# A change to a kernel

A Trainium2 kernel in raw Bass. Each change is traced through the code before it is run; then its result is given, and at the end why.

## The inputs

From the reference program:

~~~python
kernel_name = 'mk_macaron_d1_jaxref_r8_591c04'
~~~

The reference program's inputs, by name, type and shape:

~~~text
L0_attn_x: float32 [4, 512, 128]
L0_attn_Wa: float32 [128, 16]
L0_attn_ba: float32 [16]
L0_attn_We: float32 [128, 16]
L0_attn_be: float32 [16]
L0_attn_Wi: float32 [128, 128]
L0_attn_Wo: float32 [128, 128]
L0_attn_Wv: float32 [128, 128]
L0_attn_Wout: float32 [128, 128]
L0_attn_chi: float32 [16]
L0_attn_beta_p: float32 [16]
L0_attn_iv_p: float32 [16]
L0_attn_ov_p: float32 [16]
L0_ffn_gate_w: float32 [128, 8]
L0_ffn_Wg: float32 [8, 128, 256]
L0_ffn_Wu: float32 [8, 128, 256]
L0_ffn_Wd: float32 [8, 256, 128]
~~~

## The kernel

This version passes the check below. Parts that the changes do not touch are left out, as marked.

~~~python
import math
from contextlib import ExitStack
import concourse.bass as bass
from concourse import mybir
P = 128
F32 = mybir.dt.float32
F32R = mybir.dt.float32r
F16 = mybir.dt.float16
BF16 = mybir.dt.bfloat16
U32 = mybir.dt.uint32
I32 = mybir.dt.int32
ALU = mybir.AluOpType
ACT = mybir.ActivationFunctionType
AX = mybir.AxisListType
LOWEST = -3.0e38
LN_EPS = 1e-5
SUM_EPS = 1e-8
class Steps:
    def __init__(self, eng, sem, turn=0, per=0):
        self.eng, self.sem, self.before, self.n, self.per = eng, sem, turn * per, 0, per
    def did(self, ins):
        self.n += 1
        ins.then_inc(self.sem, 1)
    def settle(self):
        self.eng.wait_ge(self.sem, self.before + self.n)
    def end_turn(self):
        assert self.n == self.per, (self.n, self.per)
def macaron_block(nc, x_in, Wa, ba, We, be, Wi, Wo, Wv, Wout, chi, beta_p, iv_p, ov_p, gate_w, Wg, Wu, Wd, out):
    B, S, D = x_in.shape
    H = Wa.shape[1]
    DH = D // H
    E, _, I = Wg.shape
    K = max(1, int(S / E * 2))
    C = S // P
    CL = C // 2
    T = B * C
    BE = B * E
    MI = I // P
    G = 4
    HG = H // G
    PARTS = 4
    ROWS = PARTS * DH
    TILE = P // 2
    MAX_ROW = TILE - 1
    PAIRS = HG // 2
    VW = 32
    SCORE_SCALE = 1.0 / math.sqrt(DH)
    assert D == P and K == P and S == 512 and DH == 8 and H == 16 and MI == 2 and E == 8 and BE == 32
    with ExitStack() as ctx:
        def sb(name, shape, dt=F32):
            return ctx.enter_context(nc.sbuf_tensor(name, shape, dt))
        def sem(name):
            return ctx.enter_context(nc.semaphore(name))
        ident = sb("ident", [P, P])
        zeros = sb("zeros", [P, S], F16)
        token_row = sb("token_row", [P, S])
        ones_row = sb("ones_row", [1, 64])
        slot_row = sb("slot_row", [P, K], F16)
        earlier = sb("earlier", [P, P], F16)
        ones = sb("ones", [P, P], F16)
# ... lines 61 to 98 left out
        slot = sb("slot", [P, C, BE], F16)
# ... lines 100 to 115 left out
        q_stack, k_stack = stacks[:, 0], stacks[:, 1]
# ... lines 117 to 120 left out
        max_rows = sb("max_rows", [HG * C, 2, P], F32R)
        probs = sb("probs", [P, C, HG, S])
        pick = probs[:].rearrange("p k c s -> p (k c s)").bitcast(F16).rearrange("p (b c e s) -> p b c e s", b=B, c=C, e=E)
        heads_out = sb("heads_out", [P, 2, S])
        work = heads_out[0:2 * BE, :, 0:S // 2]
        den_a = sb("den_a", [P, C, HG])
        den_b = sb("den_b", [P, C, HG])
        den_r = sb("den_r", [P, C, HG])
        HEAD_COLS = DH + 2
        turned = sb("turned", [P, C, HG, HEAD_COLS])
        combined = sb("combined", [P, T, D])
        combinedT = xnT
        picked_hi, picked_lo = picked[:, 0], picked[:, 1]
# ... lines 134 to 141 left out
        parts_dram = nc.dram_tensor("parts_dram", [2, B, H, DH, PARTS, S], F32, kind="Internal").ap()
        k_rows_dram = nc.dram_tensor("k_rows_dram", [TILE - ROWS, G * PAIRS * S], F32, kind="Internal").ap()
        ps = ctx.enter_context(nc.psum_tensor("ps", [P, 8, 512], F32))
# ... lines 145 to 148 left out
        attention_consts = sem("attention_consts")
# ... lines 150 to 154 left out
        def by(n, name):
            return [sem(f"{name}{i}") for i in range(n)]
# ... lines 157 to 186 left out
        max_scores_ready = sem("max_scores_ready")
        max_taken = sem("max_taken")
        max_turned, max_rows_ready = sem("max_turned"), sem("max_rows_ready")
        scores_ready = sem("scores_ready")
        probs_ready = sem("probs_ready")
        probs_used = sem("probs_used")
        values_ready = sem("values_ready")
        heads_copied = sem("heads_copied")
        heads_turned = sem("heads_turned")
        heads_taken = sem("heads_taken")
        dens_summed, dens_ready, dens_inverted = sem("dens_summed"), sem("dens_ready"), sem("dens_inverted")
        dve_heads = sem("dve_heads")
        heads_normed = sem("heads_normed")
        combined_turned, combinedT_ready = sem("combined_turned"), sem("combinedT_ready")
        attention_out, x_attended = sem("attention_out"), sem("x_attended")
        MAX_RING = 4
        SCORE_BANKS = (4, 5, 7)
        RING = len(SCORE_BANKS)
# ... lines 205 to 208 left out
        MAX_UNITS = HG * C
        EXP_UNITS = C * HG
        STACK_DMAS = 2 * 2 * 16
        MAX_SLOT, HEADS_SLOT = 2, 11
        SLOTS = EXP_UNITS + 2
        def score_slot(u):
            return u + (u >= MAX_SLOT) + (u >= HEADS_SLOT - 1)
        def score_bank(slot):
            return SCORE_BANKS[slot % RING]
        def max_bank(u):
            return u % MAX_RING
        def exps_before(slot):
            back = slot - RING
            if back < 0:
                back += SLOTS
                return back - 2 - EXP_UNITS + 1
            return back - (back > MAX_SLOT) - (back > HEADS_SLOT) + 1
        def max_unit(u):
            return u // HG, (u + 1) % HG
        TURN_BANK, OUT_BANK = (0, 0, 0, 4), (1, 1, 1, 5)
        HEADS_AT, TURN_AT = 3, 4
        INVERT_AT = 13
        def after(i, o, per, more=0):
            return i * (2 * per) + (per * o + more)
        def pick_bank(n):
            return 2 + 2 * (n % 3)
        block = ctx.enter_context(nc.Block())
        @block.sync
        def _(sp):
# ... lines 238 to 240 left out
            def load_expert(l, e, u):
                sp.dma_start(w_gu[:, u:u + 1, 0, :], Wg.rearrange("e d i -> d e i")[:, bass.ds(e, 1), :]).then_inc(expert_loaded[l][u], 16)
                sp.dma_start(w_gu[:, u:u + 1, 1, :], Wu.rearrange("e d i -> d e i")[:, bass.ds(e, 1), :]).then_inc(expert_loaded[l][u], 16)
                sp.dma_start(wd_sb[:, u:u + 1], Wd.rearrange("e (m p) d -> p e m d", p=P)[:, bass.ds(e, 1)]).then_inc(expert_loaded[l][u], 16)
# ... lines 245 to 261 left out
            def load_experts(l):
                with sp.Fori(1, E // 2) as i:
                    for u in range(2):
                        sp.wait_ge(down_done[l], 2 * i + (u - 1))
                        load_expert(l, 2 * i + u, u)
            load_experts(0)
            def store_parts(b):
                for half, (parts, ready) in enumerate(((part_hi, qk_hi_ready), (part_lo, qk_lo_ready))):
                    for qk in range(2):
                        blocks = parts_dram[qk, b].rearrange("h d (m n) t -> m n (h d) t", m=2)
                        sp.wait_ge(ready, 2 * b + qk + 1)
                        twice = blocks[half] if qk == 0 else blocks[:, half]
                        sp.dma_start(twice.rearrange("n r t -> r n t"),
                                     parts[:, b % 2, qk, :].bitcast(F32).unsqueeze(1).broadcast_to([P, 2, S])).then_inc(parts_stored[b % 2][qk], 16)
            def load_stacks(b, g):
                for qk, stack in enumerate((q_stack, k_stack)):
                    rows = parts_dram[qk].rearrange("b (g pp jj) d a t -> g jj b (d a) pp t", g=G, pp=PAIRS)
                    for jj in range(2):
                        sp.dma_start(stack[TILE * jj:TILE * jj + ROWS, g].bitcast(F32),
                                     rows[g, jj, bass.ds(b, 1)].squeeze(0)).then_inc(stacks_loaded[g], 16)
            def load_max_rows(n, g):
                sp.wait_ge(max_rows_ready, n + 1)
                for jj in range(2):
                    row = q_stack[TILE * jj + MAX_ROW:TILE * jj + TILE, g]
                    sp.dma_start(row.bitcast(F32).rearrange("r pp (c t) -> r (pp c) t", c=C),
                                 max_rows[2 * C * jj:2 * C * (jj + 1), g % 2, :].bitcast(F32)).then_inc(max_rows_loaded[g], 16)
            sp.wait_ge(k_rows_stored, 32)
            sp.wait_ge(gate_up_done[0], 2 * MI * E)
# ... lines 290 to 306 left out
            with sp.Fori(0, B - 1) as b:
                for step in range(1, G + 1):
                    n = b * G + step
                    sp.wait_ge(scores_ready, n * EXP_UNITS + 1)
                    load_stacks(b + 1, (step + 3) % G)
                    load_max_rows(n + 1, (step + 1) % G)
# ... lines 313 to 323 left out
        def _(pool):
            for counter, start in head_starts:
                pool.sem_inc(counter, start)
            nc.gpsimd.memset(norm_eps[:], LN_EPS).then_inc(eps_made, 1)
            nc.gpsimd.memset(ident[:], 0.0).then_inc(pool_consts, 1)
            nc.gpsimd.memset(ones[:], 1.0).then_inc(pool_consts, 1)
            nc.gpsimd.memset(ones_row[:], 1.0).then_inc(ones_row_made, 1)
            pool.wait_ge(pool_consts, 1)
            nc.gpsimd.affine_select(out=ident[:], in_=ident[:], compare_op=ALU.not_equal, fill=1.0, base=0,
                                    pattern=[[-1, P]], channel_multiplier=1).then_inc(ident_made, 1)
            pool.wait_ge(pool_consts, 2)
            nc.gpsimd.affine_select(out=earlier[:], in_=ones[:], compare_op=ALU.is_gt, fill=0.0, base=0,
                                    pattern=[[1, P]], channel_multiplier=-1).then_inc(consts_made, 1)
            nc.gpsimd.iota(slot_row[:], pattern=[[1, K]], base=1, channel_multiplier=0,
                           allow_small_or_imprecise_dtypes=True).then_inc(consts_made, 1)
            nc.gpsimd.iota(token_row[:], pattern=[[1, S]], base=0, channel_multiplier=0,
                           allow_small_or_imprecise_dtypes=True).then_inc(consts_made, 1)
            nc.gpsimd.iota(row_i[:, 0:1], pattern=[[0, 1]], base=0, channel_multiplier=1).then_inc(consts_made, 1)
            nc.gpsimd.memset(zeros[:], 0.0).then_inc(consts_made, 1)
            nc.gpsimd.iota(facts[:, :, :, :, 0], pattern=[[0, C], [0, BE]], base=0, channel_multiplier=1,
                           allow_small_or_imprecise_dtypes=True).then_inc(consts_made, 1)
            nc.gpsimd.iota(facts[:, :, :, :, 1], pattern=[[P, C], [0, BE]], base=0, channel_multiplier=0,
                           allow_small_or_imprecise_dtypes=True).then_inc(consts_made, 1)
            def attention_constants():
                nc.gpsimd.memset(bias_row[:, 0:D], 0.0).then_inc(pool_consts, 1)
                nc.gpsimd.memset(v_ext[:], 0.0).then_inc(pool_consts, 1)
                pool.wait_ge(pool_consts, 4)
                nc.gpsimd.memset(v_ext[:, :, :, :, DH + 1:DH + 2], 1.0).then_inc(attention_consts, 1)
            def halves(l):
                for b in range(B):
                    t = slice(b * C, (b + 1) * C)
                    pool.wait_ge(xn_ready[2 * l], C * (b + 1))
                    nc.gpsimd.tensor_copy(xn_hi[:, t], xn[:, t]).then_inc(pool_halves[l], 1)
                    pool.wait_ge(pool_halves[l], b + 1)
                    nc.gpsimd.tensor_tensor(xn_lo[:, t], xn[:, t], xn_hi[:, t], ALU.subtract).then_inc(halves_ready[l], 1)
            def affinity_parts(l):
                parts = facts[:].rearrange("p (h cl) b e w -> p cl h (b e) w", cl=CL)
                aff = affinity[:].rearrange("p cl h b e -> p cl h (b e)")
                rest = residue[:].rearrange("p n cl h b e -> p n cl h (b e)")
                pool.wait_ge(affinity_ready[l], 1)
                sources = (aff, rest[:, 0], rest[:, 1])
                done = 0
                for n in range(3):
                    for cl in range(CL):
                        last = nc.gpsimd.tensor_copy(parts[:, cl, :, :, 2 + n], sources[n][:, cl])
                        last.then_inc(pool_facts[l] if n < 2 else facts_ready[l], 1)
                    if n < 2:
                        done += CL
                        pool.wait_ge(pool_facts[l], done)
                        for cl in range(CL):
                            nc.gpsimd.tensor_tensor(rest[:, n, cl], sources[n][:, cl], parts[:, cl, :, :, 2 + n], ALU.subtract).then_inc(pool_facts[l], 1)
                        done += CL
                        pool.wait_ge(pool_facts[l], done)
            def split_weights(l):
                def split(i, o):
                    u = o % 2
                    pool.wait_ge(w_hi_ready[l], after(i, o, 1, 1))
                    nc.gpsimd.tensor_tensor(w_lo[:, u].rearrange("p k i -> p (k i)"), w_gu[:, u].rearrange("p k i -> p (k i)"),
                                            w_hi[:, u].rearrange("p k i -> p (k i)").bitcast(F32), ALU.subtract).then_inc(w_lo_ready[l], 1)
                split(0, 0)
                split(0, 1)
                with pool.Fori(0, E // 2 - 1) as i:
                    for o in (2, 3):
                        split(i, o)
            halves(0)
            affinity_parts(0)
            split_weights(0)
            attention_constants()
            pool.wait_ge(attention_consts, 1)
            pool.wait_ge(gates_ready, 2)
            def extend_values(b, g):
                heads = slice(g * HG, (g + 1) * HG)
                ex = expression[:, bass.ds(b * C, C), heads].unsqueeze(3)
                v = vae[:, bass.ds(b * C, C), g * HG * DH:(g + 1) * HG * DH].rearrange("p c (j d) -> p c j d", d=DH)
                nc.gpsimd.tensor_tensor(v_ext[:, g, :, :, 0:DH], v, ex.broadcast_to([P, C, HG, DH]), ALU.mult).then_inc(values_ready, 1)
                nc.gpsimd.tensor_copy(v_ext[:, g, :, :, DH:DH + 1], ex).then_inc(values_ready, 1)
            def sum_dens(b, g):
                n = b * G + g
                pool.wait_ge(heads_taken, n + 1)
                zw = z_weight[:, bass.ds(b * C, C), g * HG:(g + 1) * HG]
                nc.gpsimd.tensor_tensor(den_a[:], turned[:, :, :, DH + 1], zw, ALU.mult).then_inc(dens_summed, 1)
                pool.wait_ge(dens_summed, n + 1)
                nc.gpsimd.tensor_tensor(den_b[:], turned[:, :, :, DH], den_a[:], ALU.add).then_inc(dens_ready, 1)
            def norm_heads(b, g):
                pool.wait_ge(dens_inverted, b * G + (g + 1))
                dst = combined[:, bass.ds(b * C, C), g * HG * DH:(g + 1) * HG * DH].rearrange("p c (j d) -> p c j d", j=HG)
                nc.gpsimd.tensor_tensor(dst, turned[:, :, :, 0:DH], den_r[:].unsqueeze(3).broadcast_to([P, C, HG, DH]),
                                        ALU.mult).then_inc(heads_normed, 1)
            for g in range(G):
                extend_values(0, g)
            with pool.Fori(0, B - 1) as b:
                for g in range(G):
                    sum_dens(b, g)
                    pool.wait_ge(probs_used, b * (C * G) + (C * g + 2 * C))
                    extend_values(b + 1, g)
                    norm_heads(b, g)
# ... lines 420 to 426 left out
        def _(act):
            def root(n, b):
                t = slice(b * C, (b + 1) * C)
                act.wait_ge(var_ready[n], C * (b + 1))
                nc.scalar.activation(std[:, t], mean_var[:, t, 1], ACT.Sqrt, bias=norm_eps[:]).then_inc(std_ready[n], 1)
            def copy_xnT(n, b):
                act.wait_ge(xn_turned[n], b + 1)
                nc.scalar.copy(xnT[:, b, :], ps[:, b, :]).then_inc(xnT_ready[n], 1)
            def rotation():
                act.wait_ge(attn_weights_loaded, 16 * 12)
                nc.scalar.activation(hp[:, 0:3], head_params[:, 0:3], ACT.Exp, scale=-1.0).then_inc(act_rot, 1)
                nc.scalar.activation(hp[:, 3:4], head_params[:, 3:4], ACT.Tanh).then_inc(act_rot, 1)
                act.wait_ge(rot_ready, 1)
                nc.scalar.activation(hp[:, 10:12], hp[:, 8:10], ACT.Sin).then_inc(act_rot, 1)
            def round_weights(l, i, o):
                u = o % 2
                act.wait_ge(expert_loaded[l][u], 48 * i + 48 * (o // 2) + 48)
                if o > 1:
                    act.wait_ge(gate_up_done[l], after(i, o, 2 * MI, -2 * MI))
                nc.scalar.copy(w_hi[:, u].rearrange("p k i -> p (k i)"), w_gu[:, u].rearrange("p k i -> p (k i)")).then_inc(w_hi_ready[l], 1)
            def route(l):
                act.wait_ge(shifted_ready[l], 1)
# ... lines 449 to 459 left out
            def experts(l):
                def silus(i, o):
                    for m in range(MI):
                        act.wait_ge(gate_up_done[l], after(i, o, 2 * MI, 2 * m + 1))
                        act.wait_ge(hidden_ready[l], after(i, o, MI, m + 1))
                        nc.scalar.activation(silu[:, m, :], ps[:, 4 + 2 * m, :], ACT.Silu).then_inc(silu_ready[l], 1)
                def copy_down(i, o):
                    act.wait_ge(down_done[l], after(i, o, 1, 1))
                    nc.scalar.copy(down_out[:], ps[:, 6, :]).then_inc(down_copied[l], 1)
                silus(0, 0)
                with act.Fori(0, E // 2 - 1) as i:
# ... lines 471 to 488 left out
            def copy_qk_hi(b):
                for qk in range(2):
                    act.wait_ge(qk_projected, 2 * b + qk + 1)
                    if b >= 2:
                        act.wait_ge(parts_stored[b % 2][qk], 32 * (b // 2))
                    nc.scalar.copy(part_hi[:, b % 2, qk, :], ps[:, 4 + qk, :]).then_inc(qk_hi_ready, 1)
            def copy_max_rows(n, slot):
                act.wait_ge(max_turned, n + 1)
                nc.scalar.copy(max_rows[:, slot, :], ps[0:HG * C, score_bank(MAX_SLOT), 0:P]).then_inc(max_rows_ready, 1)
            root(1, 0)
            copy_xnT(1, 0)
            root(1, 1)
# ... lines 501 to 511 left out
            nc.scalar.activation(gate_exp, vae[:, :, D:], ACT.Exp, scale=-1.0).then_inc(gate_exp_ready, 1)
            def copy_heads(n, slot):
                act.wait_ge(probs_used, n * C + 2 * C)
                act.wait_ge(heads_turned, n + 1)
                nc.scalar.copy(heads_out[:, slot, :], ps[:, 6, :]).then_inc(heads_copied, 1)
            def take_heads(n):
                act.wait_ge(heads_turned, n + 3)
                act.wait_ge(heads_normed, n + 1)
                heads = ps[:, score_bank(HEADS_SLOT), :].rearrange("p (c j w) -> p c j w", c=C, j=HG)
                nc.scalar.copy(turned[:], heads[:, :, :, 0:HEAD_COLS]).then_inc(heads_taken, 1)
            def attend(b, step, has_before, has_next):
                n, g = b * G + step, step % G
                for u in range(EXP_UNITS):
                    act.wait_ge(scores_ready, n * EXP_UNITS + (u + 2))
                    if u % HG == 0:
                        act.wait_ge(probs_used, n * C + (u // HG + 1))
                    nc.scalar.activation(probs[:, u // HG, u % HG, :], ps[:, score_bank(score_slot(u)), :],
                                         ACT.Exp, scale=SCORE_SCALE).then_inc(probs_ready, 1)
                    if u == MAX_SLOT - 1 and has_next:
                        copy_max_rows(n + 1, (g + 1) % 2)
                    if u == HEADS_SLOT - 2 and has_before:
                        take_heads(n - 1)
                    if u == HEADS_AT and has_before:
                        copy_heads(n - 1, (g - 1) % 2)
            attend(0, 0, False, True)
# ... lines 537 to 552 left out
        def _(dve):
            def norm_stats(n, b, steps):
                tiles = range(b * C, (b + 1) * C)
                for t in tiles:
                    steps.did(nc.vector.bn_stats(out=stats[:, t, :], in_=x[:, t, :]))
                steps.settle()
                for t in tiles:
                    nc.vector.bn_aggr(out=mean_var[:, t, :], in_=stats[:, t, :]).then_inc(var_ready[n], 1)
            def norm_apply(n, b, steps):
                t0 = slice(b * C, (b + 1) * C)
                dve.wait_ge(std_ready[n], b + 1)
                steps.did(nc.vector.reciprocal(rstd[:, t0], std[:, t0]))
                steps.settle()
                for t in range(b * C, (b + 1) * C):
                    nc.vector.tensor_scalar(xn[:, t, :], x[:, t, :], mean_var[:, t, 0:1], rstd[:, t:t + 1],
                                            ALU.subtract, ALU.mult).then_inc(xn_ready[n], 1)
            def rotation_angles(steps):
# ... lines 570 to 573 left out
                for s in range(2):
                    nc.vector.tensor_copy(swapped[:, :, s], straight[:, :, 1 - s]).then_inc(swap_ready, 1)
                steps.did(nc.vector.tensor_scalar(row_i[:, 1:2], row_i[:, 0:1], 4, None, ALU.bitwise_and))
                dve.wait_ge(act_rot, 2)
# ... lines 578 to 586 left out
                steps.settle()
                nc.vector.tensor_scalar(hp[:, 9:10], hp[:, 7:8], math.pi / 2, None, ALU.add).then_inc(rot_ready, 1)
            def rotation_rows(steps):
                steps.did(nc.vector.tensor_tensor(hp[:, 12:13], hp[:, 5:6], hp[:, 6:7], ALU.mult))
# ... lines 591 to 671 left out
                def make_place(i, o):
                    u = o % 2
                    dve.wait_ge(scatter_done[l], after(i, o, 1, 1))
                    for b in range(B):
                        nc.vector.tensor_scalar(place[:, u, b, :], token_row[:], indexT[:, b, bass.ds(2 * i + o, 1)], None,
                                                ALU.is_equal).then_inc(place_ready[l], 1)
                def gate_times_up(i, o):
                    u = o % 2
                    for m in range(MI):
                        dve.wait_ge(silu_ready[l], after(i, o, MI, m + 1))
                        dve.wait_ge(gate_up_done[l], after(i, o, 2 * MI, 2 * m + 2))
                        nc.vector.tensor_tensor(hidden[:, u, m, :], silu[:, m, :], ps[:, 5 - m, :], ALU.mult).then_inc(hidden_ready[l], 1)
                def weigh(i, o, before=True):
                    u = o % 2
                    dve.wait_ge(down_turned[l], after(i, o, 1, 1))
                    if before:
                        dve.wait_ge(scatter_ready[l], after(i, o, 2))
                    nc.vector.tensor_tensor(weighted[:], ps[:, 7, :].rearrange("p (b d) -> p b d", b=B),
                                            gateT[:, :, bass.ds(2 * i + o, 1)].broadcast_to([P, B, D]), ALU.mult).then_inc(weighted_ready[l], 1)
                    dve.wait_ge(weighted_ready[l], after(i, o, 1, 2))
                    dve.wait_ge(scatter_done[l], after(i, o, 1, 1))
                    nc.vector.tensor_copy(wy_hi[:, u], weighted[:]).then_inc(scatter_ready[l], 1)
                    dve.wait_ge(scatter_ready[l], after(i, o, 2, 1))
                    nc.vector.tensor_tensor(wy_lo[:, u], weighted[:], wy_hi[:, u].bitcast(F32), ALU.subtract).then_inc(scatter_ready[l], 1)
# ... lines 696 to 707 left out
            def add_moe(l, b):
                dve.wait_ge(moe_turned[l], b + 1)
                xs = x[:, b * C:(b + 1) * C, :].rearrange("p c d -> p (c d)")
                nc.vector.tensor_tensor(xs, xs, ps[:, 4 + b, :], ALU.add).then_inc(x_added[l], 1)
            def take_max(n, step, u):
                g = step % G
                qt, j = max_unit(u)
                dve.wait_ge(max_scores_ready, n * MAX_UNITS + (u + 1))
                col = 2 * (j % 2) + j // 2
                nc.vector.tensor_reduce(neg_max[:, g, col, qt:qt + 1], ps[:, max_bank(u), :], AX.X, ALU.max, negate=True).then_inc(max_taken, 1)
            def take_maxima(n, units):
                for u in units:
                    take_max(n, n, u)
# ... lines 721 to 729 left out
            def split_qk_lo(b):
                for qk in range(2):
                    dve.wait_ge(qk_hi_ready, 2 * b + qk + 1)
                    if b >= 2:
                        dve.wait_ge(parts_stored[b % 2][qk], 32 * (b // 2))
                    nc.vector.tensor_tensor(part_lo[:, b % 2, qk, :], ps[:, 4 + qk, :], part_hi[:, b % 2, qk, :].bitcast(F32),
                                            ALU.subtract).then_inc(qk_lo_ready, 1)
            def add_bias(b):
                for w in range(2):
                    n = 2 * b + w
                    dve.wait_ge(vae_projected, n + 1)
                    nc.vector.tensor_tensor(vae[:, 2 * n:2 * n + 2, :], ps[:, 6 + w, 0:2 * (D + 2 * H)].rearrange("p (t f) -> p t f", t=2),
                                            bias_row[:].unsqueeze(1).broadcast_to([P, 2, D + 2 * H]), ALU.add).then_inc(vae_ready, 1)
# ... lines 743 to 750 left out
                if b == B - 2:
                    split_qk_lo(0)
            norm_apply(1, B - 1, steps)
            dve.wait_ge(attention_consts, 1)
            add_bias(0)
            split_qk_lo(1)
            add_bias(1)
# ... lines 758 to 764 left out
            dve.wait_ge(gate_exp_ready, 1)
            nc.vector.tensor_scalar(gate_one, gate_exp, 1.0, None, ALU.add).then_inc(gate_one_ready, 1)
            dve.wait_ge(gate_one_ready, 1)
            nc.vector.reciprocal(expression[:], gate_one[:, :, H:]).then_inc(gates_ready, 1)
            nc.vector.tensor_scalar(z_weight[:], gate_one[:, :, 0:H], SUM_EPS, None, ALU.mult).then_inc(gates_ready, 1)
            dve.wait_ge(gates_ready, 2)
            def invert_dens(n):
                dve.wait_ge(dens_ready, n + 1)
                nc.vector.reciprocal(den_r[:], den_b[:]).then_inc(dens_inverted, 1)
            def norm_heads(b, g, steps):
                n = b * G + g
                dve.wait_ge(heads_turned, n + 3)
                o = ps[:, score_bank(HEADS_SLOT), :].rearrange("p (c j w) -> p c j w", c=C, j=HG)
                zw = z_weight[:, bass.ds(b * C, C), g * HG:(g + 1) * HG]
                steps.did(nc.vector.tensor_tensor(den_a[:], o[:, :, :, DH + 1], zw, ALU.mult))
                steps.settle()
                steps.did(nc.vector.tensor_tensor(den_b[:], o[:, :, :, DH], den_a[:], ALU.add))
                steps.settle()
                steps.did(nc.vector.reciprocal(den_r[:], den_b[:]))
                steps.settle()
                dst = combined[:, bass.ds(b * C, C), g * HG * DH:(g + 1) * HG * DH].rearrange("p c (j d) -> p c j d", j=HG)
                nc.vector.tensor_tensor(dst, o[:, :, :, 0:DH], den_r[:].unsqueeze(3).broadcast_to([P, C, HG, DH]),
                                        ALU.mult).then_inc(heads_normed, 1)
            def attend(b, step):
                n = b * G + step
                for u in range(MAX_UNITS):
                    take_max(n + 2, step + 2, u)
                    if u == INVERT_AT and step > 0:
                        invert_dens(n - 1)
# ... lines 794 to 797 left out
            def copy_combined(b):
                dve.wait_ge(combined_turned, b + 1)
                nc.vector.tensor_copy(combinedT[:, b, :], ps[:, TURN_BANK[b], :]).then_inc(combinedT_ready, 1)
            def add_attention(b):
                dve.wait_ge(attention_out, b + 1)
                xs = x[:, b * C:(b + 1) * C, :].rearrange("p c d -> p (c d)")
                nc.vector.tensor_tensor(xs, xs, ps[:, OUT_BANK[b], :], ALU.add).then_inc(x_attended, 1)
                dve.wait_ge(x_attended, b + 1)
                norm_stats(2, b, norm_steps)
# ... lines 807 to 830 left out
        def _(pe):
            def chunk(c):
                return slice(c * P, (c + 1) * P)
            def turn_xn(n, b):
                for c in range(C):
                    pe.wait_ge(xn_ready[n], C * b + c + 1)
                    last = nc.tensor.transpose(ps[:, b, chunk(c)], xn[:, C * b + c, :], ident[:])
                last.then_inc(xn_turned[n], 1)
            def logits(l, b):
                pe.wait_ge(xnT_ready[2 * l], b + 1)
                for c in range(C):
                    col = ((c % CL * 2 + c // CL) * B + b) * E
                    last = nc.tensor.matmul(ps[:, 4, col:col + E], xnT[:, b, chunk(c)], gate_sb[:], start=True, stop=True)
                last.then_inc(logits_ready[l], 1)
# ... lines 845 to 891 left out
                    def product(bank, k, cols):
                        nc.tensor.matmul(ps[:, bank, :], w_hi[:, u, k, cols], tokens_hi, start=True, stop=False)
                        nc.tensor.matmul(ps[:, bank, :], w_hi[:, u, k, cols], tokens_lo, start=False, stop=False)
                        nc.tensor.matmul(ps[:, bank, :], w_lo[:, u, k, cols], tokens_hi, start=False, stop=True).then_inc(gate_up_done[l], 1)
# ... lines 896 to 903 left out
                def down(i, o):
                    u = o % 2
                    pe.wait_ge(hidden_ready[l], after(i, o, MI, 2 * MI))
                    for m in range(MI):
                        last = nc.tensor.matmul(ps[:, 6, :], wd_sb[:, u, m, :], hidden[:, u, m, :], start=(m == 0), stop=(m == MI - 1))
                    last.then_inc(down_done[l], 1)
                def turn_down(i, o):
                    pe.wait_ge(down_copied[l], after(i, o, 1, 1))
                    pe.wait_ge(weighted_ready[l], after(i, o, 1, 1))
                    for b in range(B):
                        last = nc.tensor.transpose(ps[:, 7, chunk(b)], down_out[:, chunk(b)], ident[:])
                    last.then_inc(down_turned[l], 1)
                def scatter(i, o, final):
                    u = o % 2
                    pe.wait_ge(place_ready[l], after(i, o, B, B))
                    pe.wait_ge(scatter_ready[l], after(i, o, 2, 2))
                    for b in range(B):
                        nc.tensor.matmul(ps[:, b, :], wy_hi[:, u, b, :], place[:, u, b, :], start=False, stop=False, skip_group_check=True)
                        last = nc.tensor.matmul(ps[:, b, :], wy_lo[:, u, b, :], place[:, u, b, :], start=False, stop=final, skip_group_check=True)
                        if final:
                            last.then_inc(scattered[l], 1)
                    if not final:
                        last.then_inc(scatter_done[l], 1)
# ... lines 927 to 958 left out
            def project_qk(b):
                pe.wait_ge(xnT_ready[1], b + 1)
                if b == 0:
                    pe.wait_ge(x_added[0], 2)
                for qk, w in enumerate((wi_sb, wo_sb)):
                    if b > 0:
                        pe.wait_ge(qk_lo_ready, 2 * (b - 1) + qk + 1)
                    nc.tensor.matmul(ps[:, 4 + qk, :], w[:], xnT[:, b, :], start=True, stop=True).then_inc(qk_projected, 1)
            def project_vae(b):
                pe.wait_ge(xnT_ready[1], b + 1)
                if b == 0:
                    pe.wait_ge(x_added[0], B)
                for w in range(2):
                    if b > 0:
                        pe.wait_ge(vae_ready, 2 * (b - 1) + w + 1)
                    if b == 3 and w == 1:
                        pe.wait_ge(max_rows_ready, 1)
                    for c in range(2):
                        f = slice(c * (D + 2 * H), (c + 1) * (D + 2 * H))
                        last = nc.tensor.matmul(ps[:, 6 + w, f], xnT[:, b, chunk(2 * w + c)], wvae_sb[:], start=True, stop=True)
                    last.then_inc(vae_projected, 1)
# ... lines 980 to 989 left out
            def max_scores(n, step, u):
                g = step % G
                qt, j = max_unit(u)
                rows, pp = slice(TILE * (j % 2), TILE * (j % 2) + MAX_ROW), j // 2
                pe.wait_ge(max_taken, n * MAX_UNITS + (u + 1))
                nc.tensor.matmul(ps[:, max_bank(u), :], q_stack[rows, g, pp, chunk(qt)], k_stack[rows, g, pp, :],
                                 start=True, stop=True).then_inc(max_scores_ready, 1)
            def turn_max(n, g, step=None):
                pe.wait_ge(max_taken, n * MAX_UNITS + (MAX_UNITS + MAX_RING))
                if step is not None:
                    pe.wait_ge(probs_ready, (n - 1) * EXP_UNITS + (exps_before(MAX_SLOT) + RING))
                of_heads = neg_max[:, g].rearrange("p h c -> p (h c)")
                nc.tensor.transpose(ps[0:HG * C, score_bank(MAX_SLOT), 0:P], of_heads, ident[:]).then_inc(max_turned, 1)
            def scores(n, step, u, has_before, has_next):
                g, c, j = step % G, u // HG, u % HG
                slot = score_slot(u)
                if slot - RING == MAX_SLOT and has_next:
                    pe.wait_ge(max_rows_ready, n + 2)
                elif slot - RING == HEADS_SLOT and has_before:
                    pe.wait_ge(heads_taken, n)
                else:
                    pe.wait_ge(probs_ready, n * EXP_UNITS + (exps_before(slot) + RING))
                rows, pp = slice(TILE * (j % 2), TILE * (j % 2) + TILE), j // 2
                nc.tensor.matmul(ps[:, score_bank(slot), :], k_stack[rows, g, pp, chunk(c)], q_stack[rows, g, pp, :],
                                 start=True, stop=True).then_inc(scores_ready, 1)
            def products(n, g, c):
                pe.wait_ge(probs_ready, n * EXP_UNITS + (HG * c + HG + RING))
                if c == 0:
                    pe.wait_ge(values_ready, 2 * n + 2)
                    pe.wait_ge(heads_copied, n + 1)
                for j in range(HG):
                    last = nc.tensor.matmul(ps[32 * j:32 * j + 32, 6, :], v_ext[:, g, c, j, :], probs[:, c, j, :],
                                            start=(c == 0), stop=(c == C - 1))
                last.then_inc(probs_used, 1)
            def turn_heads(n, g, exps):
                pe.wait_ge(heads_copied, n + 2)
                pe.wait_ge(probs_ready, exps + RING)
                for qt in range(C):
                    last = nc.tensor.transpose(ps[:, score_bank(HEADS_SLOT), chunk(qt)], heads_out[:, g % 2, chunk(qt)], ident[:])
                last.then_inc(heads_turned, 1)
            def attend(b, step, first=False, last_batch=False):
                g, n = step % G, b * G + step
                pe.wait_ge(max_rows_loaded[g], (b + step // G) * 32 + 32)
                has_max = not last_batch or step < 2
                if has_max:
                    pe.wait_ge(stacks_loaded[(g + 2) % G], (b + (step + 2) // G) * STACK_DMAS + STACK_DMAS)
                has_next = not last_batch or step < G - 1
                for k in range(MAX_UNITS // 2):
                    scores(n, step, 2 * k, not first, has_next)
                    if has_max:
                        max_scores(n + 2, step + 2, 2 * k)
                    scores(n, step, 2 * k + 1, not first, has_next)
                    if has_max:
                        max_scores(n + 2, step + 2, 2 * k + 1)
                    if k == 0 and has_next:
                        turn_max(n + 1, (g + 1) % G, step)
                    if last_batch and step > 1:
                        done = 2 * (step - 2) + k // 4
                        if k % 4 == 0 and done < B - 1:
                            turn_combined(done)
                        if k % 4 == 2 and done < B - 1:
                            project_out(done)
                    if k == 1 and not first:
                        products(n - 1, (g - 1) % G, C - 1)
                    if k in (3, 5, 7):
                        products(n, g, k // 2 - 1)
                    if not first and k == TURN_AT:
                        turn_heads(n - 1, g - 1, n * EXP_UNITS + exps_before(HEADS_SLOT))
            def first_maxima(n, units):
                pe.wait_ge(stacks_loaded[n], STACK_DMAS)
                for u in units:
                    max_scores(n, n, u)
# ... lines 1062 to 1068 left out
            first_maxima(1, range(MAX_UNITS // 2))
            project_vae(3)
            first_maxima(1, range(MAX_UNITS // 2, MAX_UNITS))
            pe.wait_ge(vae_ready, 2 * B)
            pe.wait_ge(qk_lo_ready, 2 * B)
            attend(0, 0, first=True)
            with pe.Fori(0, B - 1) as b:
                for step in range(1, G + 1):
                    attend(b, step)
            def turn_combined(b):
                pe.wait_ge(heads_normed, G * (b + 1) + 1)
                if 0 < b < B - 1:
                    pe.wait_ge(combinedT_ready, b)
                for c in range(C):
                    last = nc.tensor.transpose(ps[:, TURN_BANK[b], chunk(c)], combined[:, C * b + c, :], ident[:])
                last.then_inc(combined_turned, 1)
            def project_out(b):
                pe.wait_ge(combinedT_ready, b + 1)
                if 0 < b < B - 1:
                    pe.wait_ge(x_attended, b)
                for c in range(C):
                    last = nc.tensor.matmul(ps[:, OUT_BANK[b], chunk(c)], combinedT[:, b, chunk(c)], w_rot[:], start=True, stop=True)
                last.then_inc(attention_out, 1)
            for step in range(1, G):
                attend(B - 1, step, last_batch=True)
            products(B * G - 1, G - 1, C - 1)
            turn_heads(B * G - 1, G - 1, B * G * EXP_UNITS)
            turn_xn(2, 0)
            turn_combined(3)
            project_out(3)
# ... lines 1099 to 1108 left out
_INS = ["L0_attn_x", "L0_attn_Wa", "L0_attn_ba", "L0_attn_We", "L0_attn_be", "L0_attn_Wi", "L0_attn_Wo", "L0_attn_Wv",
        "L0_attn_Wout", "L0_attn_chi", "L0_attn_beta_p", "L0_attn_iv_p", "L0_attn_ov_p", "L0_ffn_gate_w", "L0_ffn_Wg",
        "L0_ffn_Wu", "L0_ffn_Wd"]
_OUTS = [((4, 512, 128), "float32")]
def kernel(**inputs):
# ... lines 1114 to 1119 left out
    for name in _INS:
        a = _np.ascontiguousarray(inputs[name])
        arrays[f"in_{name}_dram"] = a
        args.append(nc.dram_tensor(f"in_{name}_dram", a.shape, _mybir.dt.from_np(a.dtype), kind="ExternalInput").ap())
    for i, (shape, dtype) in enumerate(_OUTS):
        dt = _mybir.dt.from_np(_np.dtype(dtype))
        args.append(nc.dram_tensor(f"out_{i}_dram", shape, dt, kind="ExternalOutput").ap())
# ... lines 1127 to 1131 left out
~~~

## The check

Each version is built for the chip and then run in the instruction-level simulator with its race detector on. The run must end, and the outputs must be finite and agree with the reference within bounds. A version can fail by a data race, a semaphore race, a deadlock, NaN or inf, wrong values, a read of memory that it has not written, or a refusal by the build. The simulator fills memory that was never written with NaN and refuses most reads of bytes that still belong to an earlier tile. The race detector takes semaphore waits and drains, with what follows from them, as order. Queue order serves between TensorE's matmuls and transposes, except in the row-tile case below; on another engine it does not order a compute instruction's write after an earlier compute instruction's read, whatever the distance. It also counts as data races, when nothing orders them, two engines on one PSUM bank and 32-partition quadrant, reads included; two matmuls from different row tiles of one tiling mode into one bank and quadrant; and two Pool instructions in which different Q7 cores both read or both write the same 16 partitions, the cores being counted from each operand's start partition. A wait on an engine's compute instruction covers its earlier compute instructions. Most reads of SBUF or PSUM bytes last written under another tensor's name are refused, padding included.

## Change 1, to the kernel above

~~~diff
--- before.py
+++ after.py
@@ -54,6 +54,7 @@
         ident = sb("ident", [P, P])
         zeros = sb("zeros", [P, S], F16)
         token_row = sb("token_row", [P, S])
+        used_first = sb("used_first", [P, P])
         ones_row = sb("ones_row", [1, 64])
         slot_row = sb("slot_row", [P, K], F16)
         earlier = sb("earlier", [P, P], F16)
@@ -127,6 +128,7 @@
         den_b = sb("den_b", [P, C, HG])
         den_r = sb("den_r", [P, C, HG])
         HEAD_COLS = DH + 2
+        TURNED = C * HG * HEAD_COLS
         turned = sb("turned", [P, C, HG, HEAD_COLS])
         combined = sb("combined", [P, T, D])
         combinedT = xnT
@@ -209,24 +211,16 @@
         MAX_UNITS = HG * C
         EXP_UNITS = C * HG
         STACK_DMAS = 2 * 2 * 16
-        MAX_SLOT, HEADS_SLOT = 2, 11
-        SLOTS = EXP_UNITS + 2
-        def score_slot(u):
-            return u + (u >= MAX_SLOT) + (u >= HEADS_SLOT - 1)
-        def score_bank(slot):
-            return SCORE_BANKS[slot % RING]
+        def score_bank(step, u):
+            return SCORE_BANKS[(EXP_UNITS * step + u) % RING]
         def max_bank(u):
             return u % MAX_RING
-        def exps_before(slot):
-            back = slot - RING
-            if back < 0:
-                back += SLOTS
-                return back - 2 - EXP_UNITS + 1
-            return back - (back > MAX_SLOT) - (back > HEADS_SLOT) + 1
+        def exps_before(n, step, u):
+            return n * EXP_UNITS + (u + 1 + (RING - 1 if step == 1 and u == 0 else 0))
         def max_unit(u):
             return u // HG, (u + 1) % HG
         TURN_BANK, OUT_BANK = (0, 0, 0, 4), (1, 1, 1, 5)
-        HEADS_AT, TURN_AT = 3, 4
+        HEADS_AT, TURN_AT, TAKE_AT = 3, 2, 5
         INVERT_AT = 13
         def after(i, o, per, more=0):
             return i * (2 * per) + (per * o + more)
@@ -347,6 +341,10 @@
             def attention_constants():
                 nc.gpsimd.memset(bias_row[:, 0:D], 0.0).then_inc(pool_consts, 1)
                 nc.gpsimd.memset(v_ext[:], 0.0).then_inc(pool_consts, 1)
+                straight = ident[:].rearrange("p (j w) -> p j w", j=HG)
+                used = HG * HEAD_COLS
+                for at, columns in ((slice(0, used), straight[:, :, 0:HEAD_COLS]), (slice(used, P), straight[:, :, HEAD_COLS:])):
+                    nc.gpsimd.tensor_copy(used_first[:, at].rearrange("p (j w) -> p j w", j=HG), columns).then_inc(attention_consts, 1)
                 pool.wait_ge(pool_consts, 4)
                 nc.gpsimd.memset(v_ext[:, :, :, :, DH + 1:DH + 2], 1.0).then_inc(attention_consts, 1)
             def halves(l):
@@ -389,7 +387,7 @@
             affinity_parts(0)
             split_weights(0)
             attention_constants()
-            pool.wait_ge(attention_consts, 1)
+            pool.wait_ge(attention_consts, 3)
             pool.wait_ge(gates_ready, 2)
             def extend_values(b, g):
                 heads = slice(g * HG, (g + 1) * HG)
@@ -494,7 +492,7 @@
                     nc.scalar.copy(part_hi[:, b % 2, qk, :], ps[:, 4 + qk, :]).then_inc(qk_hi_ready, 1)
             def copy_max_rows(n, slot):
                 act.wait_ge(max_turned, n + 1)
-                nc.scalar.copy(max_rows[:, slot, :], ps[0:HG * C, score_bank(MAX_SLOT), 0:P]).then_inc(max_rows_ready, 1)
+                nc.scalar.copy(max_rows[:, slot, :], ps[0:HG * C, 6, 2 * P:3 * P]).then_inc(max_rows_ready, 1)
             root(1, 0)
             copy_xnT(1, 0)
             root(1, 1)
@@ -517,20 +515,20 @@
             def take_heads(n):
                 act.wait_ge(heads_turned, n + 3)
                 act.wait_ge(heads_normed, n + 1)
-                heads = ps[:, score_bank(HEADS_SLOT), :].rearrange("p (c j w) -> p c j w", c=C, j=HG)
-                nc.scalar.copy(turned[:], heads[:, :, :, 0:HEAD_COLS]).then_inc(heads_taken, 1)
+                heads = ps[:, 6, 0:TURNED].rearrange("p (c j w) -> p c j w", c=C, j=HG)
+                nc.scalar.copy(turned[:], heads).then_inc(heads_taken, 1)
             def attend(b, step, has_before, has_next):
                 n, g = b * G + step, step % G
                 for u in range(EXP_UNITS):
                     act.wait_ge(scores_ready, n * EXP_UNITS + (u + 2))
                     if u % HG == 0:
                         act.wait_ge(probs_used, n * C + (u // HG + 1))
-                    nc.scalar.activation(probs[:, u // HG, u % HG, :], ps[:, score_bank(score_slot(u)), :],
+                    nc.scalar.activation(probs[:, u // HG, u % HG, :], ps[:, score_bank(step, u), :],
                                          ACT.Exp, scale=SCORE_SCALE).then_inc(probs_ready, 1)
-                    if u == MAX_SLOT - 1 and has_next:
+                    if u == TAKE_AT and has_before:
+                        take_heads(n - 1)
+                    if u == TAKE_AT and has_next:
                         copy_max_rows(n + 1, (g + 1) % 2)
-                    if u == HEADS_SLOT - 2 and has_before:
-                        take_heads(n - 1)
                     if u == HEADS_AT and has_before:
                         copy_heads(n - 1, (g - 1) % 2)
             attend(0, 0, False, True)
@@ -751,7 +749,7 @@
                 if b == B - 2:
                     split_qk_lo(0)
             norm_apply(1, B - 1, steps)
-            dve.wait_ge(attention_consts, 1)
+            dve.wait_ge(attention_consts, 3)
             add_bias(0)
             split_qk_lo(1)
             add_bias(1)
@@ -774,7 +772,7 @@
             def norm_heads(b, g, steps):
                 n = b * G + g
                 dve.wait_ge(heads_turned, n + 3)
-                o = ps[:, score_bank(HEADS_SLOT), :].rearrange("p (c j w) -> p c j w", c=C, j=HG)
+                o = ps[:, 6, 0:TURNED].rearrange("p (c j w) -> p c j w", c=C, j=HG)
                 zw = z_weight[:, bass.ds(b * C, C), g * HG:(g + 1) * HG]
                 steps.did(nc.vector.tensor_tensor(den_a[:], o[:, :, :, DH + 1], zw, ALU.mult))
                 steps.settle()
@@ -971,7 +969,7 @@
                 for w in range(2):
                     if b > 0:
                         pe.wait_ge(vae_ready, 2 * (b - 1) + w + 1)
-                    if b == 3 and w == 1:
+                    if b == 3 and w == 0:
                         pe.wait_ge(max_rows_ready, 1)
                     for c in range(2):
                         f = slice(c * (D + 2 * H), (c + 1) * (D + 2 * H))
@@ -994,38 +992,35 @@
                 pe.wait_ge(max_taken, n * MAX_UNITS + (u + 1))
                 nc.tensor.matmul(ps[:, max_bank(u), :], q_stack[rows, g, pp, chunk(qt)], k_stack[rows, g, pp, :],
                                  start=True, stop=True).then_inc(max_scores_ready, 1)
-            def turn_max(n, g, step=None):
+            def turn_max(n, g, copied=None):
                 pe.wait_ge(max_taken, n * MAX_UNITS + (MAX_UNITS + MAX_RING))
-                if step is not None:
-                    pe.wait_ge(probs_ready, (n - 1) * EXP_UNITS + (exps_before(MAX_SLOT) + RING))
+                if copied is not None:
+                    pe.wait_ge(heads_copied, copied)
                 of_heads = neg_max[:, g].rearrange("p h c -> p (h c)")
-                nc.tensor.transpose(ps[0:HG * C, score_bank(MAX_SLOT), 0:P], of_heads, ident[:]).then_inc(max_turned, 1)
-            def scores(n, step, u, has_before, has_next):
+                nc.tensor.transpose(ps[0:HG * C, 6, 2 * P:3 * P], of_heads, ident[:]).then_inc(max_turned, 1)
+            def scores(n, step, u):
                 g, c, j = step % G, u // HG, u % HG
-                slot = score_slot(u)
-                if slot - RING == MAX_SLOT and has_next:
-                    pe.wait_ge(max_rows_ready, n + 2)
-                elif slot - RING == HEADS_SLOT and has_before:
-                    pe.wait_ge(heads_taken, n)
-                else:
-                    pe.wait_ge(probs_ready, n * EXP_UNITS + (exps_before(slot) + RING))
+                pe.wait_ge(probs_ready, exps_before(n, step, u))
                 rows, pp = slice(TILE * (j % 2), TILE * (j % 2) + TILE), j // 2
-                nc.tensor.matmul(ps[:, score_bank(slot), :], k_stack[rows, g, pp, chunk(c)], q_stack[rows, g, pp, :],
+                nc.tensor.matmul(ps[:, score_bank(step, u), :], k_stack[rows, g, pp, chunk(c)], q_stack[rows, g, pp, :],
                                  start=True, stop=True).then_inc(scores_ready, 1)
-            def products(n, g, c):
+            def products(n, g, c, first=False, has_next=True):
                 pe.wait_ge(probs_ready, n * EXP_UNITS + (HG * c + HG + RING))
                 if c == 0:
                     pe.wait_ge(values_ready, 2 * n + 2)
-                    pe.wait_ge(heads_copied, n + 1)
+                    if not first:
+                        pe.wait_ge(heads_taken, n)
+                    if has_next:
+                        pe.wait_ge(max_rows_ready, n + 2)
                 for j in range(HG):
                     last = nc.tensor.matmul(ps[32 * j:32 * j + 32, 6, :], v_ext[:, g, c, j, :], probs[:, c, j, :],
                                             start=(c == 0), stop=(c == C - 1))
                 last.then_inc(probs_used, 1)
-            def turn_heads(n, g, exps):
+            def turn_heads(n, g):
                 pe.wait_ge(heads_copied, n + 2)
-                pe.wait_ge(probs_ready, exps + RING)
                 for qt in range(C):
-                    last = nc.tensor.transpose(ps[:, score_bank(HEADS_SLOT), chunk(qt)], heads_out[:, g % 2, chunk(qt)], ident[:])
+                    at = HG * HEAD_COLS * qt
+                    last = nc.tensor.transpose(ps[:, 6, at:at + P], heads_out[:, g % 2, chunk(qt)], used_first[:])
                 last.then_inc(heads_turned, 1)
             def attend(b, step, first=False, last_batch=False):
                 g, n = step % G, b * G + step
@@ -1035,26 +1030,26 @@
                     pe.wait_ge(stacks_loaded[(g + 2) % G], (b + (step + 2) // G) * STACK_DMAS + STACK_DMAS)
                 has_next = not last_batch or step < G - 1
                 for k in range(MAX_UNITS // 2):
-                    scores(n, step, 2 * k, not first, has_next)
+                    scores(n, step, 2 * k)
                     if has_max:
                         max_scores(n + 2, step + 2, 2 * k)
-                    scores(n, step, 2 * k + 1, not first, has_next)
+                    scores(n, step, 2 * k + 1)
                     if has_max:
                         max_scores(n + 2, step + 2, 2 * k + 1)
-                    if k == 0 and has_next:
-                        turn_max(n + 1, (g + 1) % G, step)
+                    if k == TURN_AT and has_next:
+                        turn_max(n + 1, (g + 1) % G, None if first else n + 1)
+                    if k == TURN_AT and not first:
+                        turn_heads(n - 1, g - 1)
                     if last_batch and step > 1:
                         done = 2 * (step - 2) + k // 4
-                        if k % 4 == 0 and done < B - 1:
+                        if k % 4 == 1 and done < B - 1:
                             turn_combined(done)
-                        if k % 4 == 2 and done < B - 1:
+                        if k % 4 == 3 and done < B - 1:
                             project_out(done)
                     if k == 1 and not first:
                         products(n - 1, (g - 1) % G, C - 1)
                     if k in (3, 5, 7):
-                        products(n, g, k // 2 - 1)
-                    if not first and k == TURN_AT:
-                        turn_heads(n - 1, g - 1, n * EXP_UNITS + exps_before(HEADS_SLOT))
+                        products(n, g, k // 2 - 1, first, has_next)
             def first_maxima(n, units):
                 pe.wait_ge(stacks_loaded[n], STACK_DMAS)
                 for u in units:
@@ -1069,6 +1064,7 @@
             first_maxima(1, range(MAX_UNITS // 2))
             project_vae(3)
             first_maxima(1, range(MAX_UNITS // 2, MAX_UNITS))
+            pe.wait_ge(attention_consts, 3)
             pe.wait_ge(vae_ready, 2 * B)
             pe.wait_ge(qk_lo_ready, 2 * B)
             attend(0, 0, first=True)
@@ -1077,7 +1073,9 @@
                     attend(b, step)
             def turn_combined(b):
                 pe.wait_ge(heads_normed, G * (b + 1) + 1)
-                if 0 < b < B - 1:
+                if b == 0:
+                    pe.wait_ge(max_taken, B * G * MAX_UNITS + MAX_RING)
+                elif b < B - 1:
                     pe.wait_ge(combinedT_ready, b)
                 for c in range(C):
                     last = nc.tensor.transpose(ps[:, TURN_BANK[b], chunk(c)], combined[:, C * b + c, :], ident[:])
@@ -1092,7 +1090,7 @@
             for step in range(1, G):
                 attend(B - 1, step, last_batch=True)
             products(B * G - 1, G - 1, C - 1)
-            turn_heads(B * G - 1, G - 1, B * G * EXP_UNITS)
+            turn_heads(B * G - 1, G - 1)
             turn_xn(2, 0)
             turn_combined(3)
             project_out(3)
~~~

### Trace

1. The hunks, in order.
 - SBUF: `used_first` [128,128] F32 (512 B per partition) and `TURNED = C*HG*HEAD_COLS` = 160.
 - Slots go; `score_bank(step,u)`, `exps_before(n,step,u)`, `TURN_AT` 2 and `TAKE_AT` 5 come in.
 - Pool: two copies fill `used_first`; `attention_consts` reaches 3; Pool and DVE wait for 3.
 - ACT: `copy_max_rows` reads bank 6 columns 256:384, `take_heads` bank 6 columns 0:160, both after exp u=5.
 - DVE `norm_heads` reads bank 6.
 - `project_vae(3)` waits for `max_rows_ready` at w=0.
 - PE: `turn_max`, `scores`, `products` and `turn_heads` get new banks and waits; `attend` is reordered; it waits for `attention_consts` 3; `turn_combined(0)` waits on `max_taken`.

2. `used_first`. `used` = 4*10 = 40. The views are [128,4,10] and [128,4,22], and both sides match. Column 10j+w copies `ident` column 32j+w. Who orders the read of `ident`? `pool.wait_ge(pool_halves[l], b + 1)` in `halves(0)` waits on Pool work later than the affine_select, so it covers it. All operands start at partition 0, so each core stays on its own partitions. PE reads it after `pe.wait_ge(attention_consts, 3)`. The increments are 2 copies + 1 memset = 3, so each wait for 3 needs them all.

3. Permuted transpose. The Trainium skill gives the PE transpose as `in.T @ identity`, so output column 10j+w receives heads row 32j+w. For qt=0..3 the outputs are columns 0:128, 40:168, 80:208 and 120:248. Does a later transpose spoil earlier useful columns? qt=1 starts at 40, just past qt=0's useful 0:40, and likewise onward; useful data ends at 160. Would an overlap accumulate? Before the change the same call wrote over scores left in bank 7 by start=True matmuls and came out right, so it overwrites. The last column, 247, lies below 256, where the maxima start.

4. Accumulation in bank 6. The Trainium skill says a first matmul clears the written bits of its whole bank and quadrants. Does `turn_max` or `turn_heads` fall inside an open products group? Chunks 0,1,2 run at k=3,5,7, and chunk 3 at k=1 of the next step. Both transposes run at k=2, after chunk 3 and before the next chunk 0. No group is open.

5. Head starts, inferred from waits, as their table is left out: `probs_ready` 3, `scores_ready` 1 (the last exp waits for 257 with 256 scores), `probs_used` 4, `heads_copied` 1, `heads_turned` 2, `heads_normed` 1, `max_taken` 4, `heads_taken` and `max_rows_ready` 0.

6. Score banks. The start index is 0,1,2,0,1 for steps 0..4. Step 4 ends at 79%3 = 1 and the next trip's step 1 starts at 16%3 = 1: the same bank. `exps_before` adds 2 there, giving n*16+3, so all n*16 earlier exps are done. Then u=1 (index 2) needs previous u=13 and waits through u=14; u=2 (index 0) needs u=14 and waits through u=15; u=3 needs the new u=0 and has it. Other transitions are continuous: step 0 ends on 0, step 1 begins on 1. ACT uses the same step. With the head start of 1, exp u=15 does not need the next score, so the stricter wait makes no cycle.

7. Bank 6 between engines, attend n=5. Products(4,3) at k=1 raise `probs_used` to 24; `copy_heads(4)` after u=3 waits for 4*4+8 = 24. PE at k=2 waits `heads_copied` 6 (1+5), so ACT's read has ended before `turn_max`. `turn_heads(4)` waits for 6 too. ACT after u=5 runs `take_heads(4)`, waiting `heads_turned` 7 (2+5), and only then `copy_max_rows(6)`, waiting `max_turned` 7. So no ACT read overlaps a transpose. At k=3 products(5,0) waits `heads_taken` 5 and `max_rows_ready` 7, both reads. The dropped `heads_copied` wait is covered by the one in `turn_heads`.
 First trip: no heads; products(0,0) waits `max_rows_ready` 2. Last: n=15 has no maxima and waits only for heads. DVE reads the final heads after `heads_turned` 18.

8. Does that wait chain deadlock? Scores 0..5 are issued before k=2's transposes, needing exps through u=2; `copy_heads` follows u=3. Scores 6 and 7 need exps through u=4. `take_heads(4)` needs norm_heads(3), fed by DVE's `invert_dens(3)` in attend(4), whose maxima and turned heads come from PE's attend(4). All are earlier.

9. Startup. `turn_max(0,0)` moves from bank 7 to 6; its call is in left-out lines. Before, it needed add_bias(2) w=1 finished; w=0 is earlier on the same DVE queue, so the same wait covers bank 6. The wait in `project_vae(3)` moves to w=0. The turn already had to precede that call, because the old w=1 wait sat inside it, and add_bias(3) could not precede the maxima. `attend(0,0)` follows `vae_ready` 8, so bank 6 is free.

10. Last batch. Turning combined(0) at k=1 now precedes `turn_max`, whose wait had protected banks 0 and 1. The new wait is 256+4 = 260, exactly all maxima. In attend(15), `project_out(2)` stands before products(15,0) at k=3. Could left-out DVE inversions block it? Printed old order put project_out(0) before turn_heads(13), and project_out(2) before the old `heads_taken` wait at u=12; inversions legal then still find their work earlier now. Those DVE lines are left out, so that rests on this reasoning.
 After the loop, bank 4 for turn_combined(3): the removed `exps + RING` wait was 259, and products(15,3) waits 240+12+4+3 = 259. Closed.
 Second-layer use of bank 6 follows turn_combined(3), which waits `heads_normed` 17, the DVE's last read.

11. Shapes and space. `heads` is [128,4,4,10], equal to `turned`; DVE takes one PSUM input. The SBUF growth is 512 B; the total cannot be formed.

12. No fault follows from the printed lines. The riskiest access is products chunk 0 overwriting bank 6 while ACT reads heads or maxima; the waits on `heads_taken` n and `max_rows_ready` n+2 close it. The residual risk is in unseen head starts and DVE order. The forecast is a pass.

Verdict before the run: it passes the check (chance of passing: 88 in 100).

### Result

The version passed the check. It also gave the right result on a Trainium2 chip.

## Why change 1 passed

A near version failed with a data race:

~~~text
PsumBankConflict: PSUM bank conflict (core 0): PE WRITE(ps) and the earlier DVE READ(ps) both use PSUM bank 0, partitions 0-31, and nothing orders them: the earlier instruction is DVE instruction #550 and engine PE is only synchronized with DVE instructions through #549.
Prior Instruction I-2479 : DVE TensorReduce wait:S[max_scores_ready]>=253 out=[dt.float32@neg_max_set+59:[[64, 128], [1, 1]]] in=[dt.float32@ps_set:[[4096, 128], [1, 512]]] op=AluOpType.max axis=AxisListType.X negate=True  update:S[max_taken]++1
[cut]
~~~

From that version to this one:

~~~diff
--- before.py
+++ after.py
@@ -1043,7 +1043,7 @@
                     if last_batch and step > 1:
                         done = 2 * (step - 2) + k // 4
-                        if k % 4 == 0 and done < B - 1:
+                        if k % 4 == 1 and done < B - 1:
                             turn_combined(done)
-                        if k % 4 == 2 and done < B - 1:
+                        if k % 4 == 3 and done < B - 1:
                             project_out(done)
                     if k == 1 and not first:
@@ -1074,5 +1074,7 @@
             def turn_combined(b):
                 pe.wait_ge(heads_normed, G * (b + 1) + 1)
-                if 0 < b < B - 1:
+                if b == 0:
+                    pe.wait_ge(max_taken, B * G * MAX_UNITS + MAX_RING)
+                elif b < B - 1:
                     pe.wait_ge(combinedT_ready, b)
                 for c in range(C):
~~~

The easiest place to break is `turn_combined(0)`. It writes PSUM bank 0 (`TURN_BANK[0]`), one of the four banks the maxima use. In the last batch's step 2, n = 14, `turn_max` is now at `TURN_AT` = 2 and `turn_combined(0)` comes earlier. Attend(14) issues no maxima, so no other `max_taken` wait stands in front. `heads_normed` 5 concerns batch 0 and says nothing of maxima set 15.

The added `pe.wait_ge(max_taken, B * G * MAX_UNITS + MAX_RING)` closes it: 256 + 4 = 260 means all 256 reductions are done. It also covers bank 1 for `project_out(0)`, which follows on PE.

The near version lacked that branch. Its message names I-2479, a DVE reduction waiting for `max_scores_ready` 253: 15*16 + 13, so n = 15, u = 12, and `max_bank(12)` = 0. PE's last earlier wait, before `max_scores` n = 15, u = 15, is 240 + 16 = 256. Less the inferred head start of 4, that is 252 reductions, ending at u = 11. So #549 is likely u = 11 and #550 u = 12. The message does not name the PE instruction; it is likely a transpose of `turn_combined(0)`.

In the kernel before the change, `turn_max` at k = 0 waited for 15*16 + 16 + 4 = 260 first. The rule is in the check's statement and the message; the Trainium skill's PSUM page says such a collision is a hardware error.

The trace in hindsight. The forecast was right. Step 10 decided it: it saw that `turn_combined(0)` now precedes `turn_max`, "whose wait had protected banks 0 and 1", and counted the new wait as 260, which is exact. The near version's failure bears that out. 

Step 12 ranks the bank 6 handover as riskiest, while the near run broke at the place closed in step 10; the bank 6 reasoning of step 7 also recounts correctly.

Step 5 infers the head starts, step 9 relies on the left-out startup calls, and step 10 on left-out DVE inversions. The pass settles these for the checker: no deadlock or race appeared there. The chip result shows right values for the run reported.

To carry over. When a transpose or other instruction that carries a semaphore wait is moved later on PE, list the later writers that relied on that wait, and check that each PSUM bank they reuse still has a wait covering its last reader, here `max_taken` 260 before bank 0.
